# A change to a kernel

A Trainium2 kernel in raw Bass. Each change is traced through the code before it is run; then its result is given, and at the end why.

## The inputs

From the reference program:

~~~python
kernel_name = 'mk_xattn_seq_d1_seqx_r2_13e2b8'
_drawn_inputs = setup_inputs
def setup_inputs(seed: int=0):
    np.random.seed(seed)
    _w = jnp.asarray
    def _rec_inputs():
        import jax
        import jax.numpy as jnp
        _rk = jax.random.key(seed)
        x = -0.0002928 + 1 * jax.random.normal(jax.random.fold_in(_rk, 1), (8, 1024, 512), jnp.float32)
        _lenS = 1024 - jax.random.randint(jax.random.fold_in(_rk, 7), (8,), 0, max(1, 1024 // 4) + 1, jnp.int32)
        _lenS2 = 64 - jax.random.randint(jax.random.fold_in(_rk, 8), (8,), 0, max(1, 64 // 4) + 1, jnp.int32)
        _ctx_1024P = jax.random.normal(jax.random.fold_in(_rk, 11), (8, 16, 512), jnp.float32)
        _ctx_1024c = jax.random.dirichlet(jax.random.fold_in(_rk, 511), 0.3 * jnp.ones((16,), jnp.float32), (8, 64))
        _ctx_1024t = jnp.einsum('bsk,bkd->bsd', _ctx_1024c, _ctx_1024P)
        _ctx_1024t = _ctx_1024t * jax.lax.rsqrt(jnp.mean(jnp.square(_ctx_1024t)) + 1e-12) * 0.953939
        ctx_1024 = -1.39393e-06 + 0.999914 * (_ctx_1024t + 0.3 * jax.random.normal(jax.random.fold_in(_rk, 611), (8, 64, 512), jnp.float32))
        return (x, ctx_1024)
    x, ctx_1024 = _rec_inputs()
    def _L0_xattn_setup():
        import jax, jax.numpy as jnp
        import numpy as np
        D_MODEL = 512
        NUM_HEADS = 16
        D_K = D_MODEL // NUM_HEADS
        LN_EPS = 1e-05
        key = jax.random.key(seed)
        ks = jax.random.split(key, 9)
        B, S = (2, 1024)
        scale = 1.0 / np.sqrt(D_MODEL)
        return {'query': jax.random.normal(ks[0], (B, S, D_MODEL), jnp.float32), 'key': jax.random.normal(ks[1], (B, S, D_MODEL), jnp.float32), 'value': jax.random.normal(ks[2], (B, S, D_MODEL), jnp.float32), 'w_q': jax.random.normal(ks[3], (D_MODEL, D_MODEL), jnp.float32) * scale, 'w_k': jax.random.normal(ks[4], (D_MODEL, D_MODEL), jnp.float32) * scale, 'w_v': jax.random.normal(ks[5], (D_MODEL, D_MODEL), jnp.float32) * scale, 'w_o': jax.random.normal(ks[6], (D_MODEL, D_MODEL), jnp.float32) * scale, 'b_o': jnp.zeros((D_MODEL,), jnp.float32), 'ln_gamma': jnp.ones((D_MODEL,), jnp.float32), 'ln_beta': jnp.zeros((D_MODEL,), jnp.float32)}
    _L0_xattn_all = _L0_xattn_setup()
    _L0_xattn_in = {k: v for k, v in _L0_xattn_all.items() if k in ('w_q', 'w_k', 'w_v', 'w_o', 'b_o', 'ln_gamma', 'ln_beta')}
    del _L0_xattn_all
    return {'x': x, 'ctx_1024': ctx_1024, 'L0_xattn_w_q': _L0_xattn_in['w_q'], 'L0_xattn_w_k': _L0_xattn_in['w_k'], 'L0_xattn_w_v': _L0_xattn_in['w_v'], 'L0_xattn_w_o': _L0_xattn_in['w_o'], 'L0_xattn_b_o': _L0_xattn_in['b_o'], 'L0_xattn_ln_gamma': _L0_xattn_in['ln_gamma'], 'L0_xattn_ln_beta': _L0_xattn_in['ln_beta']}
def setup_inputs(seed=0):
    import zlib
    import numpy as np
    out = dict(_drawn_inputs(seed))
    spreads = {'L0_xattn_b_o': (0.0, 0.1),
     'L0_xattn_ln_gamma': (1.0, 0.2),
     'L0_xattn_ln_beta': (0.0, 0.1)}
    factors = {}
    for name, (base, spread) in spreads.items():
        noise = np.random.default_rng([zlib.crc32(name.encode()), seed]).standard_normal(out[name].shape)
        drawn = base * np.exp(spread * noise) if base else spread * noise
        out[name] = jnp.asarray(drawn.astype(out[name].dtype))
    for name, factor in factors.items():
        out[name] = (out[name] * factor).astype(out[name].dtype)
    return out
~~~

## The kernel

This version passes the check below. Parts that the changes do not touch are left out, as marked.

~~~python
from contextlib import ExitStack
import concourse.bass as bass
from concourse import mybir
def cross_attention_kernel(nc, xT, x, ctxT, wqT, wkT, wvT, woT, b_o, gamma, beta, out):
    fp32, fp32r = mybir.dt.float32, mybir.dt.float32r
    ALU, ACT, AX = mybir.AluOpType, mybir.ActivationFunctionType, mybir.AxisListType
    P = 128
    DM, ROWS = xT.shape
    CTX_ROWS = ctxT.shape[1]
    BATCHES, HEADS = 8, 16
    KEYS = CTX_ROWS // BATCHES
    DK = DM // HEADS
    KT = DM // P
    CHUNK = 512
    CHUNKS = ROWS // CHUNK
    G = KT
    SLOTS = CHUNKS * G
    TILES = ROWS // P
# ... lines 19 to 25 stand in the diff
    SCALE = float(DK) ** -0.5
    EPS = 1e-5
    assert CHUNKS == 2 * BATCHES and 2 * KEYS == P and KT * P == DM and TILES == SLOTS and DK == 32
    def wait(eng, sem, value):
        if value > 0:
            eng.wait_ge(sem, value)
# ... lines 32 to 34 left out
    with ExitStack() as ctx:
        def sb(name, shape, dt, stack=ctx):
            return stack.enter_context(nc.sbuf_tensor(name, shape, dt))
        def sem(name):
            return ctx.enter_context(nc.semaphore(name))
        def tiled(names, dt, stack=ctx):
            return [sb(name, [P, KT, DM], dt, stack) for name in names]
# ... lines 42 to 52 left out
        gamma_row, beta_row = sb("gamma_row", [P, DM], fp32), sb("beta_row", [P, DM], fp32)
        signs = sb("signs", [P, 2, 2 * DK], fp32r)
        select = sb("select", [P, P], fp32r)
        eps_column = sb("eps_column", [P, 1], fp32)
        xT_raw = sb("xT_raw", [P, KT, CHUNK], fp32)
        x_hi, x_lo = sb("x_hi", [P, 2, KT, CHUNK], fp32r), sb("x_lo", [P, 2, KT, CHUNK], fp32r)
        q_hi, q_lo = sb("q_hi", [P, CHUNK], fp32r), sb("q_lo", [P, CHUNK], fp32r)
        turned = sb("turned", [P, 2 * CHUNK], fp32)
        half_max = sb("half_max", [P, 2, 32], fp32)
        max_hl, max_turned = sb("max_hl", [P, 2, 32], fp32r), sb("max_turned", [P, 32], fp32)
        max_rows = sb("max_rows", [P, CHUNK], fp32r)
        p_lo, p_hi = sb("p_lo", [P, 2, CHUNK], fp32r), sb("p_hi", [P, 2, CHUNK], fp32r)
        inverse, c_raw = sb("inverse", [P, CHUNK], fp32), sb("c_raw", [P, CHUNK], fp32)
        x_raw = sb("x_raw", [P, 2, DM], fp32)
        stats = sb("stats", [P, 2, 6], fp32)
        mean_var = sb("mean_var", [P, 2, 2], fp32)
        log_var, rstd, shift = (sb(n, [P, 2], fp32) for n in ("log_var", "rstd", "shift"))
        with ExitStack() as raw:
            wk_raw, _, ctx_raw = tiled(("wk_raw", "wk_hi_place", "ctx_raw"), fp32, raw)
        with ExitStack() as first:
            wk_lo, wk_hi, ctx_lo, ctx_hi, wv_hi = tiled(("wk_lo", "wk_hi", "ctx_lo", "ctx_hi", "wv_hi"), fp32r, first)
        c_hi, c_lo = [None, None], [None, None]
# ... lines 75 to 87 stand in the diff
            [sem(f"{n}_loaded{k}") for k in range(KT)] for n in ("ctx", "wk", "wv", "wq", "wo"))
# ... lines 89 to 95 stand in the diff
        ones_zeroed, ones_filled = sem("ones_zeroed"), sem("ones_filled")
        bias_hi_done, bias_lo_done = sem("bias_hi_done"), sem("bias_lo_done")
        first_keys_hi_done, first_keys_lo_done = sem("first_keys_hi_done"), sem("first_keys_lo_done")
        first_vbd_hi_done, first_vbd_lo_done = sem("first_vbd_hi_done"), sem("first_vbd_lo_done")
        keys_product, keys_hi_done, keys_lo_done = sem("keys_product"), sem("keys_hi_done"), sem("keys_lo_done")
        values_product, values_hi_done, values_lo_done = (
            sem("values_product"), sem("values_hi_done"), sem("values_lo_done"))
        kbd_filled = [sem(f"kbd_filled{s}") for s in range(2)]
        vbd_filled = [sem(f"vbd_filled{s}") for s in range(2)]
        ctx_hi_done, wk_hi_done, wq_hi_done, wv_hi_done, wo_hi_done = (
            sem(f"{n}_hi_done") for n in ("ctx", "wk", "wq", "wv", "wo"))
        ctx_lo_done, wk_lo_done, wq_lo_done, wv_lo_done, wo_lo_done = (
            sem(f"{n}_lo_done") for n in ("ctx", "wk", "wq", "wv", "wo"))
        x_hi_done, x_lo_done = sem("x_hi_done"), sem("x_lo_done")
        q_product, q_hi_done, q_lo_done = sem("q_product"), sem("q_hi_done"), sem("q_lo_done")
        scores_done, turned_done, half_max_done = sem("scores_done"), sem("turned_done"), sem("half_max_done")
        upper_max_done, row_max_done, max_hi_done = sem("upper_max_done"), sem("row_max_done"), sem("max_hi_done")
        max_lo_done, max_turned_done, max_rows_filled = (
            sem("max_lo_done"), sem("max_turned_done"), sem("max_rows_filled"))
        first_halves_done, first_values_done = sem("first_halves_done"), sem("first_values_done")
        shifted_done, exp_done, p_hi_done, p_lo_done = (
            sem(n) for n in ("shifted_done", "exp_done", "p_hi_done", "p_lo_done"))
        c_product, log_sum_done, inverse_done, c_raw_done = (
            sem(n) for n in ("c_product", "log_sum_done", "inverse_done", "c_raw_done"))
        c_hi_done, c_lo_done = sem("c_hi_done"), sem("c_lo_done")
        o_product, z_done, stats_done, mean_var_done = (
            sem(n) for n in ("o_product", "z_done", "stats_done", "mean_var_done"))
        log_var_done, rstd_done, shift_done, normed_done, scaled_done, y_done = (
            sem(n) for n in ("log_var_done", "rstd_done", "shift_done", "normed_done", "scaled_done", "y_done"))
        last_scaled_done, last_y_done = sem("last_scaled_done"), sem("last_y_done")
# ... lines 126 to 158 left out
        def _(sp):
# ... lines 160 to 200 left out
            def next_blocks(t):
# ... lines 202 to 206 left out
                for f in range(3 * r, 3 * r + 3):
# ... lines 208 to 210 left out
                    if f < 8:
                        fill_keys(sp, b, f // 4, f % 4)
                    else:
                        fill_values(sp, b, (f - 8) // 8, (f - 8) % 8)
            for t in range(SLOTS + OUT_LAG + 2):
                i = t - OUT_LAG + 1
                if 2 <= i < TILES:
                    sp.wait_ge(z_done, i - 1)
                    sp.dma_start(x_raw[:, i % 2, :], x[P * i:P * (i + 1), :]).then_inc(x_loaded[i % 2], 16)
                u = t + SPLIT_AHEAD + 3
                if u < SLOTS:
                    sp.wait_ge(x_lo_done, u - KT + 1)
                    load_xT(u)
                if t < SLOTS:
                    sp.wait_ge(max_turned_done, t + 1)
                    wait(sp, shifted_done, t)
                    wait(sp, bias_added, t - OUT_LAG + 2)
                    for pair in range(2):
                        sp.dma_start(max_rows[64 * pair:64 * pair + 8, :].bitcast(fp32).rearrange(
# ... lines 230 to 244 stand in the diff
                passes = [p for (l_hi, l_lo), (r_hi, r_lo) in pairs
                          for p in ((l_lo, r_hi), (l_hi, r_lo), (l_hi, r_hi))]
                for n, (lhs, rhs) in enumerate(passes):
                    mm = nc.tensor.matmul(dst, lhs, rhs, start=(first and n == 0),
                                          stop=(last and n == len(passes) - 1))
                return mm
            pe.wait_ge(keys_zeroed, 1)
            for _ in range(WARM):
                nc.tensor.matmul(ps_c[:, 0, :], kbd_hi[:, 0, 0, :], kbd_hi[:, 0, :, :], start=True, stop=True)
            for k in range(KT):
                pe.wait_ge(ctx_lo_done, k + 1)
                pe.wait_ge(wk_lo_done, k + 1)
                for g in range(G):
                    dims = slice(g * P, (g + 1) * P)
                    mm = three_passes(ps_s[:, g, :], [((wk_hi[:, k, dims], wk_lo[:, k, dims]),
# ... lines 260 to 263 left out
            def project_queries(n):
                c, g = divmod(n, G)
                wait(pe, q_lo_done, n)
                if g == 0 and c > 0:
                    pe.wait_ge(x_lo_done, KT * (c + 1))
                for k in range(KT):
                    if n == 0:
                        pe.wait_ge(x_lo_done, k + 1)
                        pe.wait_ge(wq_lo_done, k + 1)
                    mm = three_passes(ps_q[:, 0, :], [
                        ((wq_hi[:, k, g * P:(g + 1) * P], wq_lo[:, k, g * P:(g + 1) * P]),
                         (x_hi[:, c % 2, k, :], x_lo[:, c % 2, k, :]))], first=(k == 0), last=(k == KT - 1))
                mm.then_inc(q_product, 1)
            def project_values(b2, ks):
                for k in ks:
# ... lines 279 to 284 left out
                    mm = three_passes(ps_o[:, 0, :], [((ctx_hi[:, k, keys], ctx_lo[:, k, keys]),
# ... lines 286 to 289 left out
            def score(n):
                b, g, s = n // PER_BATCH, n % G, n % 2
                wait(pe, q_lo_done, n + 1)
                if n == 0:
                    pe.wait_ge(first_keys_hi_done, 4)
                    pe.wait_ge(first_keys_lo_done, 4)
                elif n % PER_BATCH == 0:
                    pe.wait_ge(kbd_filled[b % 2], 16 * 8 * ((b + 1) // 2))
                wait(pe, exp_done, n - 1)
                for step, (lhs, rhs) in enumerate(((kbd_lo, q_hi), (kbd_hi, q_lo), (kbd_hi, q_hi))):
                    for pair in range(2):
                        rows = slice(64 * pair, 64 * (pair + 1))
                        mm = nc.tensor.matmul(ps_s[:, 2 * s + pair, :], lhs[rows, b % 2, g, :], rhs[rows, :],
                                              start=(step == 0), stop=(step == 2))
                mm.then_inc(scores_done, 1)
            def subtract_max(n):
                if n == 0:
                    pe.wait_ge(select_filled, 16 * 8)
                    pe.wait_ge(bias_filled, 16)
                pe.wait_ge(max_rows_filled, 32 * (n + 1))
                for pair in range(2):
                    rows = slice(64 * pair, 64 * (pair + 1))
                    mm = nc.tensor.matmul(ps_s[:, 2 * (n % 2) + pair, :], select[rows, :], max_rows[rows, :],
                                          start=False, stop=True, skip_group_check=True)
                mm.then_inc(shifted_done, 1)
            def start_output(i):
# ... lines 316 to 327 stand in the diff
                if i == 0:
# ... lines 329 to 344 stand in the diff
                lower, upper = slice(0, 64), slice(64, 128)
                dims, tile = slice(g * P, (g + 1) * P), slice(t * P, (t + 1) * P)
                w, x_ = (wq_hi, wq_lo), (x_hi, x_lo)
                cx, wo = (c_hi[oc % 2], c_lo[oc % 2]), (wo_hi, wo_lo)
                def query(half, k, step):
                    l, r = ((1, 0), (0, 1), (0, 0))[step]
                    return nc.tensor.matmul(ps_q[:, 0, :], w[l][half, k, dims], x_[r][half, qc % 2, k, :],
                                            start=(half is lower and k == 0 and step == 0),
                                            stop=(half is upper and k == KT - 1 and step == 2))
                def output(half, k, step):
                    l, r = ((1, 0), (0, 1), (0, 0))[step]
                    return nc.tensor.matmul(ps_o[:, 0, :], cx[l][half, k, tile], wo[r][half, k, :],
                                            start=False, stop=(half is lower and k == KT - 1 and step == 2))
                if not second:
                    wait(pe, q_lo_done, n)
                    wait_context(i)
                    for k in range(KT):
                        if g == 0:
                            pe.wait_ge(x_lo_done, KT * qc + k + 1)
                        for step in range(3):
                            query(lower, k, step)
                            mm = output(upper, k, step)
# ... lines 367 to 375 left out
            def combine_values(n, second):
                b, g = n // PER_BATCH, n % G
                if second:
                    pe.wait_ge(first_values_done, n + 1)
                else:
                    pe.wait_ge(p_hi_done, n + 1)
                    wait(pe, c_raw_done, n)
                    if n == 0:
                        pe.wait_ge(values_zeroed, 10)
                        pe.wait_ge(first_vbd_hi_done, 4)
                        pe.wait_ge(first_vbd_lo_done, 4)
                    elif n % PER_BATCH == 0:
                        pe.wait_ge(vbd_filled[b % 2], 16 * 16 * ((b + 1) // 2))
                for step, (lhs, rhs) in enumerate(((vbd_lo, p_hi), (vbd_hi, p_hi), (vbd_hi, p_lo))):
                    if not second and step == 2:
                        pe.wait_ge(p_lo_done, n + 1)
                    for pair in range(2):
                        half = 1 - pair if second else pair
                        rows, cols = slice(64 * half, 64 * (half + 1)), slice(pair * P, (pair + 1) * P)
                        mm = nc.tensor.matmul(ps_c[:, pair, :], lhs[rows, b % 2, g, cols], rhs[rows, pair, :],
# ... lines 396 to 404 stand in the diff
                    combine_values(t - 2, False)
                    subtract_max(t - 1)
# ... lines 407 to 419 stand in the diff
                elif t < KT + 2:
# ... lines 421 to 431 stand in the diff
            def to_hi(dst, src):
                return nc.scalar.activation(dst, src, ACT.Copy)
            def split_hi(hi, raw, k, loaded, done):
                act.wait_ge(loaded[k], 16)
                to_hi(hi[:, k, :], raw[:, k, :]).then_inc(done, 1)
            def split_x(u):
                c, k = divmod(u, KT)
                act.wait_ge(xT_loaded[k], 16 * (c + 1))
                if k == 0:
                    wait(act, q_product, KT * (c - 1))
                to_hi(x_hi[:, c % 2, k, :], xT_raw[:, k, :]).then_inc(x_hi_done, 1)
            def values_to_hi(b2):
                act.wait_ge(values_product, b2 + 1)
                to_hi(values_hi[:, b2, :], ps_o[:, 0, :]).then_inc(values_hi_done, 1)
# ... lines 446 to 452 left out
            def queries_to_hi(n):
                wait(act, scores_done, n)
                act.wait_ge(q_product, n + 1)
                to_hi(q_hi[:, :], ps_q[:, 0, :]).then_inc(q_hi_done, 1)
            def negate_max(n):
                act.wait_ge(row_max_done, n + 1)
                wait(act, max_turned_done, n)
                nc.scalar.activation(max_hl[0:64, 0, :], max_hl[0:64, 1, :].bitcast(fp32), ACT.Identity,
                                     scale=-1.0).then_inc(max_hi_done, 1)
# ... lines 462 to 468 left out
            for g in range(G):
                act.wait_ge(keys_product, g + 1)
                to_hi(keys_hi[:, :, g, :], ps_s[:, g, :].rearrange("p (b k) -> p b k", k=KEYS)).then_inc(keys_hi_done, 1)
            act.wait_ge(keys_zeroed, 2)
            act.wait_ge(keys_hi_done, G)
            for j in range(4):
                to_hi(first_key_blocks(kbd_hi, j), first_keys_hi(j)).then_inc(first_keys_hi_done, 1)
            split_hi(wv_hi, wv_raw, 0, wv_loaded, wv_hi_done)
            queries_to_hi(0)
            for k in range(1, KT):
# ... lines 479 to 543 stand in the diff
                return nc.vector.tensor_tensor(dst, whole, hi.bitcast(fp32), ALU.subtract)
            def split_lo(raw, hi, lo, k, hi_done, lo_done):
                dve.wait_ge(hi_done, k + 1)
                to_lo(lo[:, k, :], raw[:, k, :], hi[:, k, :]).then_inc(lo_done, 1)
            def values_to_lo(b2):
                dve.wait_ge(values_hi_done, b2 + 1)
                to_lo(values_lo[:, b2, :], ps_o[:, 0, :], values_hi[:, b2, :]).then_inc(values_lo_done, 1)
                if b2 == 0:
                    for half in range(2):
                        for head in range(2):
                            to_lo(first_value_blocks(vbd_lo, half, head), first_values(ps_o[:, 0, :], half, head),
                                  first_values(values_hi[:, 0, :], half, head)).then_inc(first_vbd_lo_done, 1)
            def queries_to_lo(n):
                dve.wait_ge(q_hi_done, n + 1)
                to_lo(q_lo[:, :], ps_q[:, 0, :], q_hi[:, :]).then_inc(q_lo_done, 1)
# ... lines 559 to 572 left out
            for g in range(G):
                dve.wait_ge(keys_hi_done, g + 1)
                to_lo(keys_lo[:, :, g, :], ps_s[:, g, :].rearrange("p (b k) -> p b k", k=KEYS), keys_hi[:, :, g, :]
                      ).then_inc(keys_lo_done, 1)
# ... lines 577 to 588 stand in the diff
                dve.wait_ge(half_max_done, n + 1)
                nc.vector.tensor_reduce(half_max[0:64, 1, :], half_max[64:128, 0, :].unsqueeze(2),
                                        axis=AX.X, op=ALU.max).then_inc(upper_max_done, 1)
            def fold_halves(n):
                dve.wait_ge(upper_max_done, n + 1)
                wait(dve, max_hi_done, n)
# ... lines 595 to 674 stand in the diff
            nc.gpsimd.memset(signs[:, 0, :].bitcast(fp32), 1.0)
            nc.gpsimd.memset(signs[:, 1, :].bitcast(fp32), -1.0)
            nc.gpsimd.memset(max_rows[:, :].bitcast(fp32), 0.0)
# ... lines 678 to 689 left out
            nc.gpsimd.tensor_copy(max_rows[96:128, :], inverse[96:128, :]).then_inc(bias_hi_done, 1)
            pool.wait_ge(bias_hi_done, 1)
            nc.gpsimd.tensor_tensor(inverse[96:128, :], inverse[96:128, :], max_rows[96:128, :].bitcast(fp32),
# ... lines 693 to 698 left out
            def split_x(u):
# ... lines 700 to 703 left out
                nc.gpsimd.tensor_tensor(x_lo[:, c % 2, k, :], xT_raw[:, k, :],
                                        x_hi[:, c % 2, k, :].bitcast(fp32), ALU.subtract).then_inc(x_lo_done, 1)
            for u in range(KT, SPLIT_AHEAD):
                split_x(u)
            for t in range(SLOTS + OUT_LAG + 2):
                n = t - 2
                if 0 <= n < SLOTS:
                    pool.wait_ge(p_hi_done, n + 1)
                    nc.gpsimd.tensor_tensor(p_lo[:, :, :], probs_of(n)[:, :, :], p_hi[:, :, :].bitcast(fp32), ALU.subtract
                                            ).then_inc(p_lo_done, 1)
                n = t - 3
                if 0 <= n < SLOTS:
                    c, g = divmod(n, G)
                    pool.wait_ge(c_hi_done, n + 1)
                    nc.gpsimd.tensor_tensor(c_lo[c % 2][:, g, :], c_raw[:, :], c_hi[c % 2][:, g, :].bitcast(fp32),
                                            ALU.subtract).then_inc(c_lo_done, 1)
# ... lines 720 to 732 stand in the diff
                    pool.wait_ge(wo_hi_done, k + 1)
                    nc.gpsimd.tensor_tensor(wo_lo[:, k, :], wo_raw[:, k, :],
                                            wo_hi[:, k, :].bitcast(fp32), ALU.subtract).then_inc(wo_lo_done, 1)
# ... lines 736 to 756 left out
~~~

## The check

Each version is built for the chip and then run in the instruction-level simulator with its race detector on. The run must end, and the outputs must be finite and agree with the reference within bounds. A version can fail by a data race, a semaphore race, a deadlock, NaN or inf, wrong values, a read of memory that it has not written, or a refusal by the build. The simulator fills memory that was never written with NaN and refuses most reads of bytes that still belong to an earlier tile.

## Change 1, to the kernel above

~~~diff
--- before.py
+++ after.py
@@ -19,7 +19,7 @@
     PER_BATCH = SLOTS // BATCHES
     OUT_LAG = 7
     SPLIT_AHEAD = 5
-    LAST = 6
+    BY_DVE = (58, 59, 62, 63)
     EARLY = 5
     WARM = 10
     VALUES_AT = (2, 4, 5, 6)
@@ -75,13 +75,16 @@
         for odd in range(2):
             c_hi[odd] = sb(f"c_hi{odd}", [P, G, CHUNK], fp32r)
             c_lo[odd] = sb(f"c_lo{odd}", [P, G, CHUNK], fp32r)
-        y = sb("y", [P, 2, DM], fp32)
+        y = sb("y", [P, 4, DM], fp32)
         def ps(name, banks):
             return ctx.enter_context(nc.psum_tensor(name, [P, banks, 512], fp32))
         ps_s, ps_c, ps_q, ps_o = ps("ps_s", 4), ps("ps_c", 2), ps("ps_q", 1), ps("ps_o", 1)
-        ps_last = [ps_o[:, 0, :], ps_q[:, 0, :], ps_s[:, 0, :], ps_s[:, 1, :]]
         def out_bank(i):
-            return ps_last[i - (TILES - G)] if i >= TILES - G else ps_o[:, 0, :]
+            return {57: ps_q, 59: ps_q, 60: ps_s, 61: ps_s, 63: ps_q}.get(i, ps_o)[:, 1 if i == 61 else 0, :]
+        def by_dve(i):
+            return sum(j <= i for j in BY_DVE)
+        def by_act(i):
+            return max(i + 1, 0) - by_dve(i)
         def probs_of(n):
             return x_raw if n < EARLY else probs
         ctx_loaded, wk_loaded, wv_loaded, wq_loaded, wo_loaded = (
@@ -89,7 +92,7 @@
         bias_loaded, gains_loaded = sem("bias_loaded"), sem("gains_loaded")
         xT_loaded = [sem(f"xT_loaded{k}") for k in range(KT)]
         x_loaded = [sem(f"x_loaded{s}") for s in range(2)]
-        y_stored = [sem(f"y_stored{s}") for s in range(2)]
+        y_stored = [sem(f"y_stored{s}") for s in range(4)]
         keys_zeroed, values_zeroed, consts_done = sem("keys_zeroed"), sem("values_zeroed"), sem("consts_done")
         select_filled, bias_filled = sem("select_filled"), sem("bias_filled")
         bias_added = sem("bias_added")
@@ -230,15 +233,15 @@
                             "p (b j) -> p b j", j=32), max_turned[:, :]).then_inc(max_rows_filled, 16)
                 i = t - OUT_LAG - 2
                 if i >= 0:
-                    if i < TILES - LAST:
-                        sp.wait_ge(y_done, i + 1)
+                    if i in BY_DVE:
+                        sp.wait_ge(last_y_done, by_dve(i))
                     else:
-                        sp.wait_ge(last_y_done, i - (TILES - LAST) + 1)
-                    sp.dma_start(out[P * i:P * (i + 1), :], y[:, i % 2, :]).then_inc(y_stored[i % 2], 16)
+                        sp.wait_ge(y_done, by_act(i))
+                    sp.dma_start(out[P * i:P * (i + 1), :], y[:, i % 4, :]).then_inc(y_stored[i % 4], 16)
                 late_loads(t)
                 next_blocks(t)
-            for s in range(2):
-                sp.wait_ge(y_stored[s], 16 * TILES // 2)
+            for s in range(4):
+                sp.wait_ge(y_stored[s], 16 * TILES // 4)
         @block.tensor
         def _(pe):
             def three_passes(dst, pairs, first=True, last=True):
@@ -316,12 +319,12 @@
                 if i == 0:
                     pe.wait_ge(ones_filled, 1)
                     pe.wait_ge(values_lo_done, KT)
-                if i <= TILES - G:
-                    wait(pe, z_done, i)
-                elif i >= TILES - G + 2:
-                    pe.wait_ge(exp_done, SLOTS)
+                if i == 57:
+                    pe.wait_ge(q_lo_done, SLOTS)
+                elif i in (60, 61):
+                    pe.wait_ge(exp_done, SLOTS - 1)
                 else:
-                    pe.wait_ge(q_lo_done, SLOTS)
+                    wait(pe, z_done, {58: 57, 59: 58, 62: 59, 63: 60}.get(i, i))
                 nc.tensor.matmul(out_bank(i), signs[64:128, :, :].rearrange("p a i -> p (a i)"),
                                  max_rows[64:128, :], start=True, stop=False).then_inc(bias_added, 1)
             def wait_context(i):
@@ -329,16 +332,17 @@
                     pe.wait_ge(wo_lo_done, KT)
                 if i % G == 0:
                     pe.wait_ge(c_lo_done, G * (i // G + 1))
-            def project_output(i):
+            def project_output(i, ks):
                 c, t = divmod(i, G)
                 rows = slice(t * P, (t + 1) * P)
-                for k in range(KT):
+                for k in ks:
                     if t == 0:
                         pe.wait_ge(c_lo_done, G * c + k + 1)
                     mm = three_passes(out_bank(i), [((c_hi[c % 2][:, k, rows], c_lo[c % 2][:, k, rows]),
                                                      (wo_hi[:, k, :], wo_lo[:, k, :]))],
                                       first=False, last=(k == KT - 1))
-                mm.then_inc(o_product, 1)
+                if k == KT - 1:
+                    mm.then_inc(o_product, 1)
             def project_both(n, i, second):
                 qc, g = divmod(n, G)
                 oc, t = divmod(i, G)
@@ -396,9 +400,9 @@
                                               start=(not second and step == 0), stop=(second and step == 2))
                 mm.then_inc(c_product if second else first_values_done, 1)
             project_queries(0)
-            for t in range(SLOTS + OUT_LAG):
+            for t in range(SLOTS - 1):
                 n, i = t + 1, t - OUT_LAG
-                if n < SLOTS and i >= 0:
+                if i >= 0:
                     project_both(n, i, False)
                     score(t)
                     project_both(n, i, True)
@@ -407,13 +411,9 @@
                     start_output(i + 1)
                     combine_values(t - 2, True)
                     continue
-                if t < SLOTS:
-                    score(t)
-                if n < SLOTS:
-                    project_queries(n)
-                elif i >= 0:
-                    project_output(i)
-                if 0 <= t - 1 < SLOTS:
+                score(t)
+                project_queries(n)
+                if t >= 1:
                     subtract_max(t - 1)
                 if t < KT:
                     project_values(t // 2, range(2 * (t % 2), 2 * (t % 2) + 2))
@@ -421,11 +421,33 @@
                     project_values(t - 2, range(KT))
                 if i == -1:
                     start_output(0)
-                if 0 <= t - 2 < SLOTS:
+                if t >= 2:
                     combine_values(t - 2, False)
                     combine_values(t - 2, True)
-                if 0 <= i < TILES - 1:
-                    start_output(i + 1)
+            score(SLOTS - 1)
+            project_output(56, range(KT))
+            subtract_max(SLOTS - 2)
+            start_output(57)
+            project_output(57, range(KT))
+            combine_values(SLOTS - 3, False)
+            combine_values(SLOTS - 3, True)
+            subtract_max(SLOTS - 1)
+            start_output(58)
+            project_output(58, range(KT))
+            start_output(59)
+            project_output(59, range(KT))
+            combine_values(SLOTS - 2, False)
+            combine_values(SLOTS - 2, True)
+            for i in (60, 61):
+                start_output(i)
+                project_output(i, range(KT - 1))
+            combine_values(SLOTS - 1, False)
+            combine_values(SLOTS - 1, True)
+            for i in (62, 63):
+                start_output(i)
+                project_output(i, range(KT - 1))
+            for i in (60, 61, 62, 63):
+                project_output(i, (KT - 1,))
         @block.scalar
         def _(act):
             nc.scalar.preload_act_table_set("natural_log_exp_and_others")
@@ -479,65 +501,101 @@
                 split_hi(wv_hi, wv_raw, k, wv_loaded, wv_hi_done)
             for u in range(KT, SPLIT_AHEAD):
                 split_x(u)
-            for t in range(SLOTS + OUT_LAG + 2):
-                steady = OUT_LAG <= t < SLOTS
-                if 0 <= t - 1 < SLOTS and not steady:
+            def invert_sums(n, between=None):
+                act.wait_ge(c_product, n + 1)
+                if n == 0:
+                    act.wait_ge(bias_filled, 16)
+                wait(act, c_raw_done, n)
+                nc.scalar.activation(inverse[0:64, :], ps_c[64:128, 0, :], ACT.Ln)
+                nc.scalar.activation(inverse[64:128, :], ps_c[0:64, 1, :], ACT.Ln).then_inc(log_sum_done, 1)
+                if between is not None:
+                    negate_max(between)
+                act.wait_ge(log_sum_done, n + 1)
+                nc.scalar.activation(inverse[:, :], inverse[:, :], ACT.Exp, scale=-1.0).then_inc(inverse_done, 1)
+            def exponentials_to_hi(n):
+                act.wait_ge(exp_done, n + 1)
+                wait(act, c_product, n)
+                to_hi(p_hi[:, :, :], probs_of(n)[:, :, :]).then_inc(p_hi_done, 1)
+            def context_to_hi(n):
+                c, g = divmod(n, G)
+                if g == 0:
+                    wait(act, o_product, G * (c - 1))
+                act.wait_ge(c_raw_done, n + 1)
+                to_hi(c_hi[c % 2][:, g, :], c_raw[:, :]).then_inc(c_hi_done, 1)
+            def invert_deviation(i):
+                s = i % 2
+                act.wait_ge(mean_var_done, i + 1)
+                wait(act, rstd_done, i)
+                nc.scalar.activation(log_var[:, s:s + 1], mean_var[:, s, 1:2], ACT.Ln, bias=eps_column[:, :]
+                                     ).then_inc(log_var_done, 1)
+                act.wait_ge(log_var_done, i + 1)
+                nc.scalar.activation(rstd[:, s:s + 1], log_var[:, s:s + 1], ACT.Exp, scale=-0.5
+                                     ).then_inc(rstd_done, 1)
+            def normalise(i):
+                s = i % 2
+                act.wait_ge(shift_done, by_act(i))
+                wait(act, y_stored[i % 4], 16 * (i // 4))
+                nc.scalar.activation(y[:, i % 4, :], z[:, s, :], ACT.Identity, bias=shift[:, s:s + 1],
+                                     scale=rstd[:, s:s + 1]).then_inc(normed_done, 1)
+            def exponentiate(n):
+                act.wait_ge(shifted_done, n + 1)
+                if n == EARLY:
+                    act.wait_ge(values_product, KT)
+                wait(act, p_lo_done, n)
+                nc.scalar.activation(probs_of(n)[:, :, :], ps_s[:, 2 * (n % 2):2 * (n % 2) + 2, :], ACT.Exp,
+                                     scale=SCALE).then_inc(exp_done, 1)
+            for t in range(SLOTS - 1):
+                steady = t >= OUT_LAG
+                if t >= 1 and not steady:
                     negate_max(t - 1)
-                n = t - 3
-                if 0 <= n < SLOTS:
-                    act.wait_ge(c_product, n + 1)
-                    if n == 0:
-                        act.wait_ge(bias_filled, 16)
-                    wait(act, c_raw_done, n)
-                    nc.scalar.activation(inverse[0:64, :], ps_c[64:128, 0, :], ACT.Ln)
-                    nc.scalar.activation(inverse[64:128, :], ps_c[0:64, 1, :], ACT.Ln).then_inc(log_sum_done, 1)
-                    if steady:
-                        negate_max(t - 1)
-                    act.wait_ge(log_sum_done, n + 1)
-                    nc.scalar.activation(inverse[:, :], inverse[:, :], ACT.Exp, scale=-1.0).then_inc(inverse_done, 1)
-                n = t - 2
-                if 0 <= n < SLOTS:
-                    act.wait_ge(exp_done, n + 1)
-                    wait(act, c_product, n)
-                    to_hi(p_hi[:, :, :], probs_of(n)[:, :, :]).then_inc(p_hi_done, 1)
-                n = t - 3
-                if 0 <= n < SLOTS:
-                    c, g = divmod(n, G)
-                    if g == 0:
-                        wait(act, o_product, G * (c - 1))
-                    act.wait_ge(c_raw_done, n + 1)
-                    to_hi(c_hi[c % 2][:, g, :], c_raw[:, :]).then_inc(c_hi_done, 1)
+                if t >= 3:
+                    invert_sums(t - 3, t - 1 if steady else None)
+                if t >= 2:
+                    exponentials_to_hi(t - 2)
+                if t >= 3:
+                    context_to_hi(t - 3)
                 i = t - OUT_LAG - 1
-                s = i % 2
-                if 0 <= i < TILES:
-                    act.wait_ge(mean_var_done, i + 1)
-                    wait(act, rstd_done, i)
-                    nc.scalar.activation(log_var[:, s:s + 1], mean_var[:, s, 1:2], ACT.Ln, bias=eps_column[:, :]
-                                         ).then_inc(log_var_done, 1)
-                    act.wait_ge(log_var_done, i + 1)
-                    nc.scalar.activation(rstd[:, s:s + 1], log_var[:, s:s + 1], ACT.Exp, scale=-0.5
-                                         ).then_inc(rstd_done, 1)
+                if i >= 0:
+                    invert_deviation(i)
                 if t in VALUES_AT:
                     values_to_hi(VALUES_AT.index(t))
                 if t + SPLIT_AHEAD < SLOTS:
                     split_x(t + SPLIT_AHEAD)
                 if 3 <= t < 3 + KT:
                     split_hi(wo_hi, wo_raw, t - 3, wo_loaded, wo_hi_done)
-                if 0 <= i < TILES - LAST:
-                    act.wait_ge(shift_done, i + 1)
-                    wait(act, y_stored[s], 16 * (i // 2))
-                    nc.scalar.activation(y[:, s, :], z[:, s, :], ACT.Identity, bias=shift[:, s:s + 1],
-                                         scale=rstd[:, s:s + 1]).then_inc(normed_done, 1)
-                if t + 1 < SLOTS:
-                    queries_to_hi(t + 1)
-                n = t - 1
-                if 0 <= n < SLOTS:
-                    act.wait_ge(shifted_done, n + 1)
-                    if n == EARLY:
-                        act.wait_ge(values_product, KT)
-                    wait(act, p_lo_done, n)
-                    nc.scalar.activation(probs_of(n)[:, :, :], ps_s[:, 2 * (n % 2):2 * (n % 2) + 2, :], ACT.Exp,
-                                         scale=SCALE).then_inc(exp_done, 1)
+                if i >= 0:
+                    normalise(i)
+                queries_to_hi(t + 1)
+                if t >= 1:
+                    exponentiate(t - 1)
+            negate_max(SLOTS - 2)
+            invert_sums(SLOTS - 4)
+            exponentials_to_hi(SLOTS - 3)
+            invert_deviation(55)
+            exponentiate(SLOTS - 2)
+            negate_max(SLOTS - 1)
+            normalise(55)
+            context_to_hi(SLOTS - 4)
+            exponentials_to_hi(SLOTS - 2)
+            invert_sums(SLOTS - 3)
+            exponentiate(SLOTS - 1)
+            invert_deviation(56)
+            normalise(56)
+            context_to_hi(SLOTS - 3)
+            invert_deviation(57)
+            normalise(57)
+            exponentials_to_hi(SLOTS - 1)
+            invert_sums(SLOTS - 2)
+            context_to_hi(SLOTS - 2)
+            invert_deviation(58)
+            invert_deviation(59)
+            invert_sums(SLOTS - 1)
+            context_to_hi(SLOTS - 1)
+            for i in (60, 61):
+                invert_deviation(i)
+                normalise(i)
+            for i in (62, 63):
+                invert_deviation(i)
         @block.vector
         def _(dve):
             def to_lo(dst, whole, hi):
@@ -577,12 +635,10 @@
             for j in range(4):
                 to_lo(first_key_blocks(kbd_lo, j), first_keys(j), first_keys_hi(j)).then_inc(first_keys_lo_done, 1)
             queries_to_lo(0)
-            def shift_of(t):
-                return 0 <= t - OUT_LAG - 1 < TILES - LAST
             def shift_mean(i):
                 s = i % 2
                 dve.wait_ge(rstd_done, i + 1)
-                wait(dve, normed_done, i - 1)
+                wait(dve, normed_done, by_act(i - 2))
                 nc.vector.tensor_scalar(shift[:, s:s + 1], mean_var[:, s, 0:1], rstd[:, s:s + 1], -1.0,
                                         ALU.mult, ALU.mult).then_inc(shift_done, 1)
             def fold_up(n):
@@ -595,80 +651,107 @@
                 nc.vector.tensor_reduce(max_hl[0:64, 1, :].bitcast(fp32),
                                         half_max[0:64, :, :].rearrange("p h b -> p b h"),
                                         axis=AX.X, op=ALU.max).then_inc(row_max_done, 1)
-            for t in range(SLOTS + OUT_LAG + 2):
-                n = t - 1
-                if 0 <= n < SLOTS:
-                    dve.wait_ge(max_hi_done, n + 1)
-                    nc.vector.tensor_reduce(max_hl[64:128, 0, :].bitcast(fp32),
-                                            max_hl[0:64, :, :].bitcast(fp32).rearrange("p h b -> p b h"),
-                                            axis=AX.X, op=ALU.add).then_inc(max_lo_done, 1)
-                    dve.wait_ge(max_lo_done, n + 1)
-                    wait(dve, max_rows_filled, 32 * n)
-                    nc.vector.transpose(max_turned[:, :], max_hl[:, 0, :].bitcast(fp32)).then_inc(max_turned_done, 1)
-                n = t - 3
-                if 0 <= n < SLOTS:
-                    dve.wait_ge(inverse_done, n + 1)
-                    wait(dve, c_lo_done, n)
-                    nc.vector.tensor_tensor(c_raw[0:64, :], ps_c[0:64, 0, :], inverse[0:64, :], ALU.mult)
-                    nc.vector.tensor_tensor(c_raw[64:128, :], ps_c[64:128, 1, :], inverse[64:128, :], ALU.mult
-                                            ).then_inc(c_raw_done, 1)
-                n = t
+            def turn_max(n):
+                dve.wait_ge(max_hi_done, n + 1)
+                nc.vector.tensor_reduce(max_hl[64:128, 0, :].bitcast(fp32),
+                                        max_hl[0:64, :, :].bitcast(fp32).rearrange("p h b -> p b h"),
+                                        axis=AX.X, op=ALU.add).then_inc(max_lo_done, 1)
+                dve.wait_ge(max_lo_done, n + 1)
+                wait(dve, max_rows_filled, 32 * n)
+                nc.vector.transpose(max_turned[:, :], max_hl[:, 0, :].bitcast(fp32)).then_inc(max_turned_done, 1)
+            def divide(n):
+                dve.wait_ge(inverse_done, n + 1)
+                wait(dve, c_lo_done, n)
+                nc.vector.tensor_tensor(c_raw[0:64, :], ps_c[0:64, 0, :], inverse[0:64, :], ALU.mult)
+                nc.vector.tensor_tensor(c_raw[64:128, :], ps_c[64:128, 1, :], inverse[64:128, :], ALU.mult
+                                        ).then_inc(c_raw_done, 1)
+            def turn_scores(n):
+                s = n % 2
+                dve.wait_ge(scores_done, n + 1)
+                nc.vector.transpose(turned[:, :], ps_s[:, 2 * s:2 * s + 2, :].rearrange("p b r -> p (b r)")
+                                    ).then_inc(turned_done, 1)
+            def half_maxima(n):
+                dve.wait_ge(turned_done, n + 1)
+                nc.vector.tensor_reduce(half_max[:, 0, :], turned[:, :].rearrange("p (b i) -> p b i", i=32),
+                                        axis=AX.X, op=ALU.max).then_inc(half_max_done, 1)
+            def add_residual(i):
+                s = i % 2
+                dve.wait_ge(o_product, i + 1)
+                dve.wait_ge(x_loaded[s], 16 * (i // 2 + 1))
+                wait(dve, normed_done, by_act(i - 2))
+                wait(dve, last_scaled_done, by_dve(i - 2))
+                nc.vector.tensor_tensor(z[:, s, :], out_bank(i), x_raw[:, s, :], ALU.add).then_inc(z_done, 1)
+            def statistics(i):
+                dve.wait_ge(z_done, i + 1)
+                nc.vector.bn_stats(stats[:, i % 2, :], z[:, i % 2, :]).then_inc(stats_done, 1)
+                dve.wait_ge(stats_done, i + 1)
+                nc.vector.bn_aggr(mean_var[:, i % 2, :], stats[:, i % 2, :]).then_inc(mean_var_done, 1)
+            def finish(i):
+                s = i % 2
+                dve.wait_ge(mean_var_done, i + 1)
+                wait(dve, y_stored[i % 4], 16 * (i // 4))
+                if i == BY_DVE[0]:
+                    dve.wait_ge(gains_loaded, 32)
+                nc.vector.scalar_tensor_tensor(out=y[:, i % 4, :], in0=z[:, s, :], scalar=mean_var[:, s, 0:1],
+                                               in1=gamma_row[:, :], op0=ALU.subtract, op1=ALU.mult
+                                               ).then_inc(last_scaled_done, 1)
+                dve.wait_ge(rstd_done, i + 1)
+                dve.wait_ge(last_scaled_done, by_dve(i))
+                nc.vector.scalar_tensor_tensor(out=y[:, i % 4, :], in0=y[:, i % 4, :], scalar=rstd[:, s:s + 1],
+                                               in1=beta_row[:, :], op0=ALU.mult, op1=ALU.add
+                                               ).then_inc(last_y_done, 1)
+            for t in range(SLOTS - 1):
                 i = t - OUT_LAG
-                both = t + 1 < SLOTS and i >= 0
-                if n < SLOTS:
-                    s = n % 2
-                    dve.wait_ge(scores_done, n + 1)
-                    nc.vector.transpose(turned[:, :], ps_s[:, 2 * s:2 * s + 2, :].rearrange("p b r -> p (b r)")
-                                        ).then_inc(turned_done, 1)
-                if shift_of(t):
-                    shift_mean(t - OUT_LAG - 1)
-                if n < SLOTS:
-                    dve.wait_ge(turned_done, n + 1)
-                    nc.vector.tensor_reduce(half_max[:, 0, :], turned[:, :].rearrange("p (b i) -> p b i", i=32),
-                                            axis=AX.X, op=ALU.max).then_inc(half_max_done, 1)
-                    if not both:
-                        fold_up(n)
-                        fold_halves(n)
+                if t >= 1:
+                    turn_max(t - 1)
+                if t >= 3:
+                    divide(t - 3)
+                turn_scores(t)
+                if i >= 1:
+                    shift_mean(i - 1)
+                half_maxima(t)
+                if i < 0:
+                    fold_up(t)
+                    fold_halves(t)
                 if t in VALUES_AT:
                     values_to_lo(VALUES_AT.index(t))
-                i = t - OUT_LAG - 1
-                if TILES - LAST <= i < TILES:
-                    s = i % 2
-                    dve.wait_ge(mean_var_done, i + 1)
-                    wait(dve, y_stored[s], 16 * (i // 2))
-                    if i == TILES - LAST:
-                        dve.wait_ge(gains_loaded, 32)
-                    nc.vector.scalar_tensor_tensor(out=y[:, s, :], in0=z[:, s, :], scalar=mean_var[:, s, 0:1],
-                                                   in1=gamma_row[:, :], op0=ALU.subtract, op1=ALU.mult
-                                                   ).then_inc(last_scaled_done, 1)
-                i = t - OUT_LAG
-                if 0 <= i < TILES:
-                    s = i % 2
-                    dve.wait_ge(o_product, i + 1)
-                    dve.wait_ge(x_loaded[s], 16 * (i // 2 + 1))
-                    wait(dve, normed_done, min(i - 1, TILES - LAST))
-                    wait(dve, last_scaled_done, i - 1 - (TILES - LAST))
-                    nc.vector.tensor_tensor(z[:, s, :], out_bank(i), x_raw[:, s, :], ALU.add).then_inc(z_done, 1)
-                if t + 1 < SLOTS:
-                    queries_to_lo(t + 1)
-                if n < SLOTS and both:
-                    fold_up(n)
-                    fold_halves(n)
-                if 0 <= i < TILES:
-                    dve.wait_ge(z_done, i + 1)
-                    nc.vector.bn_stats(stats[:, i % 2, :], z[:, i % 2, :]).then_inc(stats_done, 1)
-                i = t - OUT_LAG - 1
-                if TILES - LAST <= i < TILES:
-                    s = i % 2
-                    dve.wait_ge(rstd_done, i + 1)
-                    dve.wait_ge(last_scaled_done, i - (TILES - LAST) + 1)
-                    nc.vector.scalar_tensor_tensor(out=y[:, s, :], in0=y[:, s, :], scalar=rstd[:, s:s + 1],
-                                                   in1=beta_row[:, :], op0=ALU.mult, op1=ALU.add
-                                                   ).then_inc(last_y_done, 1)
-                i = t - OUT_LAG
-                if 0 <= i < TILES:
-                    dve.wait_ge(stats_done, i + 1)
-                    nc.vector.bn_aggr(mean_var[:, i % 2, :], stats[:, i % 2, :]).then_inc(mean_var_done, 1)
+                if i >= 0:
+                    add_residual(i)
+                queries_to_lo(t + 1)
+                if i >= 0:
+                    fold_up(t)
+                    fold_halves(t)
+                    statistics(i)
+            turn_max(SLOTS - 2)
+            turn_scores(SLOTS - 1)
+            shift_mean(55)
+            half_maxima(SLOTS - 1)
+            fold_up(SLOTS - 1)
+            fold_halves(SLOTS - 1)
+            add_residual(56)
+            turn_max(SLOTS - 1)
+            divide(SLOTS - 4)
+            statistics(56)
+            shift_mean(56)
+            add_residual(57)
+            statistics(57)
+            divide(SLOTS - 3)
+            shift_mean(57)
+            for i in (58, 59):
+                add_residual(i)
+                statistics(i)
+                finish(i)
+            divide(SLOTS - 2)
+            divide(SLOTS - 1)
+            for i in (60, 61):
+                add_residual(i)
+                statistics(i)
+                shift_mean(i)
+            for i in (62, 63):
+                add_residual(i)
+                statistics(i)
+            finish(62)
+            finish(63)
         @block.gpsimd
         def _(pool):
             nc.gpsimd.memset(eps_column[:, :], EPS)
@@ -720,13 +803,13 @@
                 if t + SPLIT_AHEAD < SLOTS:
                     split_x(t + SPLIT_AHEAD)
                 i = t - OUT_LAG - 1
-                if 0 <= i < TILES - LAST:
-                    s = i % 2
+                if 0 <= i < TILES and i not in BY_DVE:
+                    s = i % 4
                     if i == 0:
                         pool.wait_ge(gains_loaded, 32)
-                    pool.wait_ge(normed_done, i + 1)
+                    pool.wait_ge(normed_done, by_act(i))
                     nc.gpsimd.tensor_tensor(y[:, s, :], y[:, s, :], gamma_row[:, :], ALU.mult).then_inc(scaled_done, 1)
-                    pool.wait_ge(scaled_done, i + 1)
+                    pool.wait_ge(scaled_done, by_act(i))
                     nc.gpsimd.tensor_tensor(y[:, s, :], y[:, s, :], beta_row[:, :], ALU.add).then_inc(y_done, 1)
                 if 3 <= t < 3 + KT:
                     k = t - 3
~~~

### Trace

1. The hunks in order.
   - Constants: `LAST` goes and `BY_DVE = (58, 59, 62, 63)` comes.
   - Buffers: `y` grows from 2 to 4 slots (2 KiB each per partition). `out_bank` is remapped over `ps_o`, `ps_q`, `ps_s`. `by_dve` and `by_act` are new.
   - Semaphores: `y_stored` goes from two to four.
   - SP: stores wait on `last_y_done` or `y_done` by the new counts, and the closing waits change.
   - PE: `start_output` waits are remapped, `project_output` takes `ks`, and the loop stops at t = 62 with an unrolled tail.
   - ACT: the loop body becomes functions, with an unrolled tail.
   - DVE: the same, with `finish` for the `BY_DVE` tiles.
   - Pool: `y` slot is `i % 4`, counts are `by_act`, and `BY_DVE` tiles are skipped.

2. Sizes: `ROWS` = 8·1024 = 8192, `CHUNKS` = 16, `G` = `KT` = 4, so `SLOTS` = `TILES` = 64. `SLOTS - 2` is 62.

3. Is the extra `y` space a problem? It grows by 4 KiB per partition. The total cannot be formed because many allocations are left out, so this stays unsummed.

4. Counts. `by_act(57)` = 58, `by_act(58)` = 58, `by_act(60)` = 59, `by_act(61)` = 60; `by_dve(58)` = 1, `by_dve(59)` = 2, `by_dve(62)` = 3, `by_dve(63)` = 4. ACT normalises 0..57, 60, 61, which is 60 increments of `normed_done`, and the same tiles give `shift_done`. `normalise(60)` waits for `shift_done` 59, met by shifts 0..57 and 60. Stores: each of four slots receives 16 tiles, and 16·64//4 = 256 matches.

5. Banks in the tail. Tile 57 takes `ps_q` after `q_lo_done` 64, the last reader of query 63. Tile 58 takes `ps_o` after `z_done` 57 (tile 56 read out). Tile 59 takes `ps_q` after `z_done` 58. Tiles 60 and 61 take `ps_s` banks 0 and 1, which slot 62 used; `exp_done` 63 covers `exponentiate(62)`. Tiles 62 and 63 wait for `z_done` 59 and 60, the reads of 58 and 59. Could a later `start=True` clear another open group? Each of the four open groups has its own bank, so none is touched.

6. Context operands. `project_output(60, range(3))` waits for `c_lo_done` 61, 62, 63, and the final `(KT - 1,)` pass waits for 64. Tiles 61..63 follow on the same queue, so those waits cover them.

7. First and middle trips. At t = 0 only `score(0)` and `project_queries(1)` run on PE, as before. At t = 30 the steady body is unchanged: `project_both(31, 23, ...)`, `subtract_max(29)`, `start_output(24)`. At t = 62 PE ends with `start_output(56)` and `combine_values(60, True)`; ACT has done `context_to_hi(59)`, `invert_deviation(54)`, `exponentiate(61)`; DVE has done `divide(59)`, `statistics(55)`.

8. The tail, first part. ACT: `negate_max(62)`, `invert_sums(60)` (`c_product` 61 is there), `exponentials_to_hi(61)`, `invert_deviation(55)`. DVE: `turn_max(62)`, then `turn_scores(63)` after PE's `score(63)`, `shift_mean(55)`, the folds, `add_residual(56)`. SP at t = 62 sends the max rows, PE runs `subtract_max(62)`, ACT runs `exponentiate(62)` and `negate_max(63)`, DVE runs `turn_max(63)` and `divide(60)`. SP's t = 63 transfer waits for `bias_added` 58, which `start_output(57)` supplies ahead of `subtract_max(63)`. No stop here.

9. Second part. `combine_values(61)` needs `c_raw_done` 61, given by `divide(60)`. ACT: `context_to_hi(60)`, `exponentials_to_hi(62)`, `invert_sums(61)`, `exponentiate(63)` (Pool's `p_lo` for 62 comes at its t = 64, ahead of its `c_lo` for 61). Then `invert_deviation(56)`, `normalise(56)`. DVE: `statistics(56)`, `shift_mean(56)`, `add_residual(57)`, `statistics(57)`, `divide(61)`. This brings `c_raw_done` to 62, so `context_to_hi(61)` runs, then `invert_deviation(57)` (`rstd_done` = 58) and `normalise(57)` after `shift_mean(57)`.

10. Third part, ACT: `exponentials_to_hi(SLOTS - 1)` needs `c_product` 63; PE reaches `combine_values(62)` with `c_raw_done` 62 and `p_lo_done` 63 met, so this passes. `invert_sums(62)` passes. Next is `context_to_hi(SLOTS - 2)`: `act.wait_ge(c_raw_done, n + 1)` with n = 62, so it waits for 63. Only after it stand `invert_deviation(58)` and `invert_deviation(59)`.

11. Third part, DVE: after `shift_mean(57)` comes `for i in (58, 59)`: `add_residual(58)`, `statistics(58)`, `finish(58)`. Its first instruction can issue (`y_stored[2]` at 16·14 covers tile 54, stored at SP's t = 63). Then `dve.wait_ge(rstd_done, i + 1)` asks for 59. `divide(SLOTS - 2)` stands after the whole loop.

12. Can anything else supply either count? `c_raw_done` is incremented only in `divide`; calls 0..61 give 62, and the 63rd is `divide(62)`. `rstd_done` is incremented only in `invert_deviation`; calls 0..57 give 58, and the 59th is `invert_deviation(58)`. So ACT holds at `c_raw_done` ≥ 63 until DVE passes `finish(58)`, and DVE holds at `rstd_done` ≥ 59 until ACT passes `context_to_hi(62)`. The Trainium skill's architecture page gives each engine its own instruction stream with its own program counter; neither queue can reach past its wait. The cycle closes on every schedule.

13. Remaining places, briefly. In the old code the DVE did the divide at the head of each trip, before the second half of the last-tile work, so this order is new. `rstd` slot 0 rewritten by tile 60 follows `mean_var_done` 61, issued after `finish(58)`. Pool keeps `range(SLOTS + OUT_LAG + 2)` and would wait at its c_lo for slot 62, behind the same cycle.

14. Weighing: banks, counts and slot reuse close, but the ACT and DVE tails wait on each other around tile 58 and slot 62. The forecast is a hang near the end of the run, on every schedule, with outputs from tile 58 on never stored.

Verdict before the run: it deadlocks (chance of passing: 2 in 100).

### Result

The version deadlocked.

~~~text
DeadlockException: Deadlock detected!
simulate(): machine quiescent with 40 timeline(s) still parked — deadlock:
  core 0 I-10040: parked on SemWait { wait: SyncWait { sync_type: semaphore, id: 197, ant_name: Some("rstd_done"), wait_mode: sem_ge_imm, wait_value: Some(59), wait_reg: None }, receive_overhead_ns: 11 }
  core 0 I-10769: parked on SemWait { wait: SyncWait { sync_type: semaphore, id: 190, ant_name: Some("c_hi_done"), wait_mode: sem_ge_imm, wait_value: Some(63), wait_reg: None }, receive_overhead_ns: 35 }
  core 0 I-5996: parked on SemWait { wait: SyncWait { sync_type: semaphore, id: 191, ant_name: Some("c_lo_done"), wait_mode: sem_ge_imm, wait_value: Some(63), wait_reg: None }, receive_overhead_ns: 29 }
[cut]
~~~

## Trying a fix

Steps 10 to 12 found this fault. The message's `rstd_done` 59 is the DVE wait in `finish(58)`; `c_hi_done` 63 and `c_lo_done` 63 sit behind `context_to_hi(62)`, which needs `divide(62)`. The repair issues that divide before tile 58; its inputs need nothing of tile 58.

~~~diff
--- before.py
+++ after.py
@@ -738,9 +738,9 @@
             divide(SLOTS - 3)
             shift_mean(57)
+            divide(SLOTS - 2)
             for i in (58, 59):
                 add_residual(i)
                 statistics(i)
                 finish(i)
-            divide(SLOTS - 2)
             divide(SLOTS - 1)
             for i in (60, 61):
~~~

`divide(62)` needs `inverse_done` 63, hence `combine_values(62)`, behind `start_output(59)`, whose `z_done` 58 comes from `add_residual(57)`. It then releases ACT to `invert_deviation(58)`. `divide(63)` must stay after the loop, since `invert_sums(63)` follows both deviations. No count or size changes. The risk is a race in the tail that the hang hid; the printed slots and banks close, so a pass is likely. Chance of passing: 87 in 100.

The patched version passed the check.

The run confirms that the loop's hang is gone and that no second fault stood behind it in the simulator; the patched version was not run on a chip. The patch cures the fault. It gives up the chance for tile 58's `add_residual` and `statistics` to run before `divide(62)`. By the code, moving both `invert_deviation(58)` and `invert_deviation(59)` ahead of `context_to_hi(SLOTS - 2)` on ACT would serve as well; that was not run. Moving only the first would leave `finish(59)` waiting for `rstd_done` 60 while ACT waits for `divide(62)` behind the loop.

The try says that `divide(63)` must stay after the loop, which is stricter than the code. `invert_deviation(59)` needs only `statistics(59)`, so `divide(63)` must come after `statistics(59)` but could stand before `finish(59)`.

## Why change 1 failed

The deciding rule is that each engine passes its waits in program order, so an increment that stands behind a wait cannot come until that wait is met, and it never comes if that wait in turn depends on it. It follows from the separate instruction streams that step 12 names.

The earlier kernel was protected because DVE divided at the head of each trip, before that trip's `rstd_done` wait. A chip would hang too: the Trainium skill's hang page lists unsatisfiable semaphore waits as a kernel-level cause.

The trace in hindsight. The forecast was right. Steps 10 to 12 decided it, and step 13 foresaw Pool's stop at slot 62.

Step 14 falls one tile short in "outputs from tile 58 on never stored": the first tile not stored is 57. Pool reaches slot 62's `c_hi_done` wait at its t = 65, ahead of that trip's work on tile 57's `y`, so `y_done` stops at 57 and SP's wait for 58 is never met. Step 7 is false in "At t = 0 only `score(0)` and `project_queries(1)` run on PE": `if t < KT:` also runs `project_values(0, range(0, 2))` at t = 0, in the old code as well, and the verdict does not rest on it.

The failing run settles the cycle but does not show the bank reuse of step 5 or the slot counts of step 4; the patched version keeps those lines and passed in the simulator. Step 3 left the space total open, and the patched version keeps the larger `y` and was built.

To carry over. When a loop shared by two engines is unrolled into hand-ordered tails, list each engine's waits in program order. For each wait, find the increment that meets it and the waits that stand ahead of that increment, and follow those in the same way through every engine concerned. An increment may stand behind a wait on another engine, but the chain must never lead back to an increment that stands behind the wait where it began.
